# A change to a kernel

A Trainium2 kernel in raw Bass. Each change is traced through the code before it is run; then its result is given, and at the end why.

## The inputs

From the reference program:

~~~python
kernel_name = 'mk_adaln_d2_jaxref_r8_ebb0d4'
~~~

The reference program's inputs, by name, type and shape:

~~~text
L0_attn_x: float32 [4, 1024, 128]
L0_attn_context: float32 [2, 256, 128]
L0_attn_Wqkvu: float32 [512, 128]
L0_attn_bqkvu: float32 [512]
L0_attn_Wout: float32 [128, 128]
L0_attn_bout: float32 [128]
L0_attn_theta: float32 [16, 1, 8]
L0_attn_ln_w: float32 [128]
L0_attn_ln_b: float32 [128]
L0_ffn_Wg: float32 [128, 8]
L0_ffn_bg: float32 [8]
L0_ffn_W1: float32 [8, 128, 512]
L0_ffn_W2: float32 [8, 128, 512]
L0_ffn_W3: float32 [8, 512, 128]
L0_c: float32 [4, 128]
L0_wmod: float32 [128, 768]
L1_attn_Wq: float32 [128, 1024]
L1_attn_bq: float32 [1024]
L1_attn_Wk: float32 [128, 1024]
L1_attn_bk: float32 [1024]
L1_attn_Wv: float32 [128, 1024]
L1_attn_bv: float32 [1024]
L1_attn_Wo: float32 [1024, 128]
L1_attn_bo: float32 [128]
L1_ffn_router_w: float32 [128, 16]
L1_ffn_wg_r: float32 [16, 128, 32]
L1_ffn_wu_r: float32 [16, 128, 32]
L1_ffn_wd_r: float32 [16, 32, 128]
L1_ffn_wg_s: float32 [2, 128, 64]
L1_ffn_wu_s: float32 [2, 128, 64]
L1_ffn_wd_s: float32 [2, 64, 128]
L1_c: float32 [4, 128]
L1_wmod: float32 [128, 768]
~~~

## The kernel

This version passes the check below. Parts that the changes do not touch are left out, as marked.

~~~python
from contextlib import ExitStack
import numpy as np
import concourse.bass as bass
from concourse import mybir
from concourse.alu_op_type import AluOpType as ALU
ACT = mybir.ActivationFunctionType
F32 = mybir.dt.float32
F32R = mybir.dt.float32r
I32 = mybir.dt.int32
AX = mybir.AxisListType
P = 128
B, T, D = 4, 1024, 128
TB = T // P
NT = B * TB
G4 = 4
EPS = 1e-5
E0, H0 = 8, 512
CAP = int(B * T / E0 * 1.25)
ST = CAP // P
NSLOT = E0 * CAP
NH, DH = 16, 64
HD = NH * DH
HG = 4
NG = NH // HG
E1, MR = 16, 32
NS, MS = 2, 64
MB = E1 * MR // P
# ... lines 28 to 42 left out
class Sync:
    def __init__(self, nc, ctx):
        self.nc = nc
        mk = lambda n, e: Engine(n, e, ctx.enter_context(nc.semaphore(f"done_{n}")))
# ... lines 47 to 51 left out
    def mark(self, name, e):
        self.marks[name] = (e, self.turn, e.k, e.base if isinstance(e.base, int) else None)
# ... lines 54 to 67 left out
    def need(self, waiter, *names, apart=False):
        latest = {}
        for name in names:
            if name in self.marks:
                e, v = self.value(name)
                latest[e.name] = max(latest.get(e.name, (e, v)), (e, v), key=lambda x: x[1])
        waits = []
        for e, v in latest.values():
            key = (id(waiter), e.name)
            turn, done = self.waited.get(key, (-1, (0, 0)))
            if turn == self.turn and done >= v:
                continue
            self.waited[key] = (self.turn, v)
            waits.append((e.sem, e.base + v[1] if v[0] else v[1]))
        if apart and any(not isinstance(value, int) for _, value in waits):
            waits = [(sem, value if isinstance(value, int) else waiter.to_reg(value)) for sem, value in waits]
            waiter.wait_ge(next(e.sem for e in self.all if e.eng is waiter), 1)
        for sem, value in waits:
            waiter.wait_ge(sem, value)
    def need_apart(self, waiter, *names):
        self.need(waiter, *names, apart=True)
    def loop(self, first, last, body):
        def counted(n):
            self.turn += 1
            before = [e.k for e in self.all]
            body(n)
            return [e.k - b for e, b in zip(self.all, before)]
        for e in self.all:
            e.base += e.k
            e.k = 0
        got = counted(first)
        for e, g in zip(self.all, got):
            e.per = g
        start = [e.base + g for e, g in zip(self.all, got)]
        with self.nc.Fori(first + 1, last) as n:
            for e, s in zip(self.all, start):
                e.base, e.k = n * e.per + (s - (first + 1) * e.per), 0
            again = counted(n)
            assert again == got, (got, again)
        for e, s in zip(self.all, start):
            e.base, e.k = s + (last - first - 1) * e.per, 0
        self.turn += 1
        for m, (e, turn, k, base) in list(self.marks.items()):
            if turn == self.turn - 1 and base is None:
                self.marks[m] = (e, turn, k - e.per, e.base)
# ... lines 113 to 115 left out
class Kernel:
    def __init__(self, nc, ctx, io):
        self.nc, self.ctx, self.io = nc, ctx, io
        self.mem, self.outer, self.scratch = ctx, [], {}
        self.s = Sync(nc, ctx)
        self.pe, self.act, self.dve, self.pool, self.sp = nc.tensor, nc.scalar, nc.vector, nc.gpsimd, nc.sync
        self.psum = ctx.enter_context(nc.psum_tensor("psum", [P, 8, 512], F32))
        self.bank = [self.psum[:, i, :] for i in range(8)]
        self.dma_sems, self.dma_total = {}, {}
    def sb(self, name, shape, dt=F32):
        return self.mem.enter_context(self.nc.sbuf_tensor(f"sb_{name}", shape, dt))
    def phase(self):
        self.outer.append(self.mem)
        self.mem = ExitStack()
        self.scratch = {}
    def end_phase(self):
        for waiter in (self.pe, self.act, self.dve, self.pool, self.sp):
# ... lines 133 to 137 left out
    def V(self, name, ins):
        self.s.did(name, self.s.dve, ins)
    def S(self, name, ins):
        self.s.did(name, self.s.act, ins)
    def M(self, name, ins):
        self.s.did(name, self.s.pe, ins)
    def GP(self, name, ins):
        self.s.did(name, self.s.pool, ins)
    def load(self, name, out, in_, queue=None):
        sem = self.ctx.enter_context(self.nc.semaphore(f"dma_{name}"))
        self.dma_sems[name] = sem
        self.dma_total[name] = 16
        (queue or self.sp).dma_start(out, in_).then_inc(sem, 16)
    def loaded(self, waiter, *names):
        for name in names:
            waiter.wait_ge(self.dma_sems[name], self.dma_total[name])
    def stats(self, tag, tiles, buf):
        v, need, V = self.dve, self.s.need, self.V
        st, mv, y, h, t, nm = buf
        n = len(tiles)
        for i, x in enumerate(tiles):
            ins = v.bn_stats(st[:, i, :], x)
        V(f"{tag}.st", ins)
        yield DVE, 0.2 * n
        self.s.need_apart(v, f"{tag}.st")
        for i in range(n):
            ins = v.bn_aggr(mv[:, i, :], st[:, i, :])
        V(f"{tag}.mv", ins)
        yield DVE, 0.07 * n
        need(v, f"{tag}.mv")
        V(f"{tag}.v", v.tensor_scalar(t[:, 0:n], mv[:, 0:n, 1], EPS, None, ALU.add))
        V(f"{tag}.h", v.tensor_scalar(h[:, 0:n], mv[:, 0:n, 1], EPS, -0.5, ALU.add, ALU.mult))
        yield DVE, 0.15
        need(v, f"{tag}.v")
        V(f"{tag}.y", v.tensor_scalar(y[:, 0:n].bitcast(I32), t[:, 0:n].bitcast(I32), -0.5, 1597463007.0,
                                      ALU.mult, ALU.add))
        yield DVE, 0.07
        for _ in range(3):
            need(v, f"{tag}.y")
            V(f"{tag}.t", v.tensor_tensor(t[:, 0:n], y[:, 0:n], y[:, 0:n], ALU.mult))
            yield DVE, 0.07
            need(v, f"{tag}.t")
            V(f"{tag}.t", v.tensor_tensor(t[:, 0:n], t[:, 0:n], h[:, 0:n], ALU.mult))
            yield DVE, 0.07
            need(v, f"{tag}.t")
            V(f"{tag}.y", v.scalar_tensor_tensor(y[:, 0:n], t[:, 0:n], 1.5, y[:, 0:n], ALU.add, ALU.mult))
            yield DVE, 0.07
        need(v, f"{tag}.y")
        V(f"{tag}.nm", v.scalar_tensor_tensor(nm[:, 0:n], mv[:, 0:n, 0], -1.0, y[:, 0:n], ALU.mult, ALU.mult))
        yield DVE, 0.07
    def normed(self, name, tag, outs, tiles, buf, *free):
        _, _, y, _, _, nm = buf
        self.s.need_apart(self.act, f"{tag}.nm", *free)
        for i, (out, x) in enumerate(zip(outs, tiles)):
            ins = self.act.activation(out, x, ACT.Identity, scale=y[:, i:i + 1], bias=nm[:, i:i + 1])
        self.S(name, ins)
    def stat_buffers(self, tag, n):
        return (self.sb(f"{tag}_st", [P, n, 6]), self.sb(f"{tag}_mv", [P, n, 2]), self.sb(f"{tag}_y", [P, n]),
                self.sb(f"{tag}_h", [P, n]), self.sb(f"{tag}_t", [P, n]), self.sb(f"{tag}_nm", [P, n]))
    def setup(self):
        nc, io, v, s, pe = self.nc, self.io, self.dve, self.s, self.pe
        need, V, S, M = s.need, self.V, self.S, self.M
        sb = self.sb
        self.X = sb("x", [P, NT, D])
        self.cols = sb("cols", [P, io["cols"].shape[1]])
        self.consts = sb("consts", [P, io["consts"].shape[1]])
        self.rowsb = sb("rows", [P, io["rows"].shape[1]])
        self.mT = [sb(f"mt{i}", [P, 6, B]) for i in range(2)]
# ... lines 206 to 213 stand in the diff
        self.H2 = sb("h2", [P, NT, D])
        self.LG = sb("lg", [P, NT, E0])
        self.l0_route_buffers()
        self.phase()
        self.wmod = sb("wmod", [P, 6 * D])
        self.W0 = sb("w0", [P, 4 * D])
        self.WoT = sb("wo0", [P, D])
        self.load("cols", self.cols[:], io["cols"])
        self.load("consts", self.consts[:], io["consts"])
        self.load("wmod0", self.wmod[:], io["wmod0"], self.act)
        for b in range(B):
            self.load(f"x{b}", self.X[:, b * TB:(b + 1) * TB, :],
                      io["x"][b].rearrange("(c p) d -> p c d", p=P), self.act if b % 2 else self.sp)
            if b == 0:
                self.load("rows", self.rowsb[:], io["rows"].to_broadcast([P, io["rows"].shape[1]]))
                self.load("w0", self.W0[:], io["w0"], self.act)
        self.load("wo0", self.WoT[:], io["wo0"])
        at = 0
        self.c = {}
        for name, w in CONSTS:
            self.c[name] = self.consts[:, at:at + w]
            at += w
        at = 0
        for name, w in COLS:
            self.c[name] = self.cols[:, at:at + w]
            at += w
        at = 0
        for name, w in ROWS:
            self.c[name] = self.rowsb[:, at:at + w]
            at += w
        self.zero = sb("zero", [P, 10 * D])
        self.GP("zero", self.pool.memset(self.zero[:], 0.0))
        self.disp = nc.dram_tensor("disp", [NSLOT, D], F32).ap()
        self.eout = nc.dram_tensor("eout", [NSLOT + 1, D], F32).ap()
        need(self.sp, "zero")
        sem = self.ctx.enter_context(nc.semaphore("dma_zeroed"))
# ... lines 250 to 255 left out
        self.sp.dma_start(self.eout[NSLOT:NSLOT + 1, :], self.zero[0:1, 0:D]).then_inc(sem, 16)
        self.loaded(self.act, "cols")
        S("sc", self.act.activation(self.sc[:], self.c["cT"].rearrange("p (l b) -> p l b", l=2), ACT.Silu))
    def modulations(self, lay):
        v, s, pe, act = self.dve, self.s, self.pe, self.act
        need, V, S, M = s.need, self.V, self.S, self.M
        w, mT, mB = self.wmod, self.mT[lay], self.mB[lay]
# ... lines 263 to 301 left out
    def rotation(self):
        v, s, pe, act = self.dve, self.s, self.pe, self.act
        need, V, S, M = s.need, self.V, self.S, self.M
# ... lines 305 to 341 left out
        for k in range(2):
            for half in range(2):
                bk = self.bank[5 + half]
# ... lines 345 to 353 left out
        sb = self.sb
        self.qT = sb("q_t", [P, NT * P])
        self.uT = sb("u_t", [P, NT * P])
        self.xn = sb("xn", [P, G4, D])
        self.hT = sb("h_t", [P, G4 * P])
# ... lines 359 to 374 left out
    def l0_stats(self, b):
        tiles = [self.X[:, b * TB + i, :] for i in range(TB)]
        at = slice(b * TB, (b + 1) * TB)
# ... lines 378 to 380 left out
    def l0_normed(self, b, half):
        n0 = b * TB + half * G4
        _, _, y, _, _, nm = self.stA
        self.s.need_apart(self.act, f"ln1.{b}", "l0.xT")
        for i in range(G4):
            ins = self.act.activation(self.xn[:, i, :], self.X[:, n0 + i, :], ACT.Identity,
                                      scale=y[:, bass.ds(n0 + i, 1)], bias=nm[:, bass.ds(n0 + i, 1)])
        self.S("l0.xn", ins)
    def l0_keys(self, b, half):
        v, s, pe, act, bank = self.dve, self.s, self.pe, self.act, self.bank
        need, V, S, M = s.need, self.V, self.S, self.M
        n0 = b * TB + half * G4
        sl = tokens(n0, G4)
# ... lines 394 to 401 left out
        S("l0.hT", act.activation(self.hT[:], bank[0], ACT.Identity, scale=at1(self.mT[0][:, 1, :], b),
                                  bias=at1(self.mT[0][:, 0, :], b)))
        yield ACTE, 0.7
        for j, bk in ((0, bank[3]), (1, bank[0])):
# ... lines 406 to 446 left out
        both = bank[5][:, 0:2 * D].rearrange("p (k d) -> p k d", k=2)
# ... lines 448 to 452 left out
        need, v = self.s.need, self.dve
# ... lines 454 to 456 left out
        need, v = self.s.need, self.dve
# ... lines 458 to 461 left out
    def l0_queries(self, b, half):
        v, s, pe, act, bank = self.dve, self.s, self.pe, self.act, self.bank
        need, V, S, M = s.need, self.V, self.S, self.M
        n0 = b * TB + half * G4
        sl = tokens(n0, G4)
# ... lines 467 to 482 left out
    def l0_output(self, b, half):
        v, s, pe, act, bank = self.dve, self.s, self.pe, self.act, self.bank
        need, V, S, M = s.need, self.V, self.S, self.M
        n0 = b * TB + half * G4
        sl = tokens(n0, G4)
# ... lines 488 to 510 left out
    def l0_moe_input(self, b, half):
        v, s, pe, act, bank = self.dve, self.s, self.pe, self.act, self.bank
        need, V, S, M = s.need, self.V, self.S, self.M
        n0 = b * TB + half * G4
        tiles = [self.X[:, n0 + i, :] for i in range(G4)]
# ... lines 516 to 558 left out
    def layer0_attention(self):
# ... lines 560 to 563 left out
        def body(b, first=False, last=False):
            if not first:
                before = [self.l0_output(b - 1, 1), self.l0_moe_input(b - 1, 0)]
            self.together(self.l0_queries(b, 0), *([] if first else before),
                          None if last else self.l0_keys(b + 1, 0),
                          self.l0_route(b - 2) if not isinstance(b, int) or b > 1 else None,
                          self.l0_stats(3) if first else None)
            self.l0_out_weights(b)
            self.together(self.l0_queries(b, 1), self.l0_output(b, 0),
                          None if first else self.l0_moe_input(b - 1, 1),
                          None if last else self.l0_keys(b + 1, 1))
            if not last:
                self.l0_close_state()
# ... lines 577 to 594 left out
        v, need, V = self.dve, self.s.need, self.V
# ... lines 596 to 626 left out
        sb = self.sb
        self.top = [sb(f"top{k}", [P, NT]) for k in range(2)]
        self.oh = [sb(f"oh{k}", [P, TB, E0]) for k in range(2)]
        self.label, self.seq, self.pre, self.rwk = (sb(f"rt_{x}", [P, TB, E0]) for x in ("label", "seq", "pre", "wk"))
# ... lines 631 to 634 left out
    def l0_route(self, b):
        v, s, pe, bank = self.dve, self.s, self.pe, self.bank
        need, V, M = s.need, self.V, self.M
# ... lines 638 to 646 left out
        flat = label[:].rearrange("p n e -> p (n e)")
        at, w = 2 * D, TB * E0
# ... lines 649 to 677 left out
        for k in range(2):
# ... lines 679 to 700 left out
            V(f"r0.slot{k}", v.tensor_copy(self.slot[k][:, bt], sf[:]))
            yield small
    def l0_dispatch(self, b):
        g = self.pool
        self.s.need(g, "r0.slot0", "r0.slot1", "l0.H2")
        if b == 0:
            self.loaded(g, "zeroed")
            self.dma_sems["dispatched"] = self.ctx.enter_context(self.nc.semaphore("dma_dispatched"))
            self.dma_total["dispatched"] = 2 * NT * 16
        for n in range(b * TB, (b + 1) * TB):
            for k in range(2):
                g.indirect_dma_start(out=self.disp, out_offset=bass.IndirectOffsetOnAxis(
                    ap=self.slot[k][:, n:n + 1], axis=0), in_=self.H2[:, n, :], in_offset=None,
                    bounds_check=NSLOT - 1, oob_is_err=False).then_inc(self.dma_sems["dispatched"], 16)
    def l0_weights(self):
        v, s, act = self.dve, self.s, self.act
        need, V, S = s.need, self.V, self.S
        V("r0.d", v.tensor_tensor(self.w0[1][:], self.top[1][:], self.top[0][:], ALU.subtract))
# ... lines 719 to 721 left out
        self.load("wmod1", self.wmod[:], self.io["wmod1"])
# ... lines 723 to 725 left out
        need(v, "r0.w")
        V("r0.w", v.reciprocal(self.w0[0][:], self.w0[0][:]))
        need(v, "r0.w")
        V("r0.w", v.tensor_tensor(self.w0[1][:], self.w0[1][:], self.w0[0][:], ALU.mult))
# ... lines 730 to 737 stand in the diff
        ws = sb("e_ws", [P, 2, 2, 2, H0], F32R)
        hs = sb("e_hs", [P, NB, CAP])
        sg = sb("e_sg", [P, CAP])
        y = sb("e_y", [P, ST, D])
        sem = lambda n: self.ctx.enter_context(nc.semaphore(n))
# ... lines 743 to 748 left out
        def load_weights(e, i):
            sp.dma_start(w12[:, i, 0, :], io["w1"][e]).then_inc(s_w[i], 16)
            sp.dma_start(w12[:, i, 1, :], io["w2"][e]).then_inc(s_w[i], 16)
        def load_w3(e, i):
            sp.dma_start(w3[:, i, :, :], io["w3"][e].rearrange("(m p) d -> p m d", p=P)).then_inc(s_w3[i], 16)
        def load_slots(e, i):
            sp.dma_start(xe[:, i, :, :], self.disp[bass.ds(e * CAP, CAP), :].rearrange("(a p) d -> p a d", p=P)
                         ).then_inc(s_x[i], 16)
        def split_weights(m, use, i):
            cols = slice(m * P, (m + 1) * P)
            act.wait_ge(s_w[i], use * 32)
            need(act, f"e.mm{i}")
            S("e.wh", act.copy(ws[:, i, 0, :, cols], w12[:, i, :, cols]))
            need(v, "e.wh")
            V(f"e.ws{i}", v.tensor_tensor(ws[:, i, 1, :, cols], w12[:, i, :, cols],
                                          ws[:, i, 0, :, cols].bitcast(F32), ALU.subtract))
        def turn_slots(use, i):
            pe.wait_ge(s_x[i], use * 16)
            need(pe, "e.xT")
            for a in range(ST):
                bk, col = (6, a) if a < 4 else (7, 0)
                ins = pe.transpose(bank[bk][:, col * P:(col + 1) * P], xe[:, i, a, :], self.c["ident"])
            M("e.tr", ins)
            s.mark(f"e.tr{i}", s.pe)
# ... lines 773 to 778 left out
        def product(out, w, i, m, cols):
            for k, (wp, xp) in enumerate(((0, 0), (0, 1), (1, 0))):
                ins = pe.matmul(out, ws[:, i, wp, w, m * P:(m + 1) * P], xT[:, i, xp, cols],
                                start=(k == 0), stop=(k == 2))
            return ins
# ... lines 784 to 792 left out
        def body(pair, last=False):
            for i in range(2):
# ... lines 795 to 800 left out
                for m in range(NB):
                    for half in range(2):
# ... lines 803 to 807 left out
                        S(f"e.sg{half}", act.activation(sg[:, cols], bank[2 * half][:, 0:HC], ACT.Silu))
                        need(v, f"e.sg{half}", f"e.mm{i}", "e.down")
                        V(f"e.h{half}", v.tensor_tensor(hs[:, m, cols], bank[2 * half + 1][:, 0:HC], sg[:, cols],
                                                        ALU.mult))
                    if more:
                        split_weights(m, pair + 1 + i, 1 - i)
                if more:
                    turn_slots(pair + 1 + i, 1 - i)
                need(pe, "e.h0", "e.h1")
                pe.wait_ge(s_w3[i], (pair + 1) * 16)
                for a in range(ST):
                    bk, col = (4, a) if a < 4 else (5, 0)
                    need(pe, f"e.y{min(a, 4) // 4}")
                    for m in range(NB):
                        ins = pe.matmul(bank[bk][:, col * P:(col + 1) * P], hs[:, m, a * P:(a + 1) * P],
                                        w3[:, i, m, :], start=(m == 0), stop=(m == NB - 1))
                M("e.down", ins)
                need(act, "e.down")
                if not isinstance(e, int) or e > 0:
                    act.wait_ge(s_y, e * 16)
                S("e.y0", act.copy(y[:, 0:4, :], bank[4].rearrange("p (a d) -> p a d", d=D)))
                S("e.y1", act.copy(y[:, 4, :], bank[5][:, 0:P]))
                if not last:
                    need(sp, "e.down")
                    load_w3(e + 2, i)
                need(sp, "e.y1")
                sp.dma_start(self.eout[bass.ds(e * CAP, CAP), :].rearrange("(a p) d -> p a d", p=P),
                             y[:]).then_inc(s_y, 16)
        s.loop(0, PAIRS - 1, body)
        body(PAIRS - 1, last=True)
        self.dma_sems["experts"], self.dma_total["experts"] = s_y, E0 * 16
        s.mark("experts", s.act)
        for e in (self.sp, self.act, self.dve, self.pe, self.pool):
            e.wait_ge(s_y, E0 * 16)
        self.end_phase()
# ... lines 843 to 848 stand in the diff
        self.Wo = sb("a_wo", [P, HD // P, D])
        self.csQ = sb("a_csq", [P, 2, T])
        self.G = [sb(f"a_g{k}", [P, NT, D]) for k in range(2)]
        self.state = sb("a_state", [P, NG, 2, 2, 2 * (DH + 1)])
        self.load("wq1", self.Wq[:], io["wq1"], self.act)
        self.load("wk1", self.Wk[:], io["wk1"])
        self.load("wv1", self.Wv[:], io["wv1"], self.act)
        self.load("wo1", self.Wo[:], io["wo1"].rearrange("(m p) d -> p m d", p=P))
        self.load("csq", self.csQ[:].rearrange("p k t -> p (k t)"), io["csq"].to_broadcast([P, 2 * T]), self.act)
# ... lines 858 to 873 stand in the diff
        self.Kb = each("kb", [P, HG, DH])
        self.Kr = each("kr", [P, 2, HG, DH])
        self.Va = each("va", [P, HG, DH + 1])
        self.KT = each("kt", [P, 2, P])
        self.Sm = each("sm", [P, 2, 2, P], 2)
        self.den = sb("a_den", [P, HG])
# ... lines 880 to 889 stand in the diff
        self.V("a.init", v.memset(self.state[:], 0.0))
    def a_mix(self, n):
        v, s = self.dve, self.s
        need, V = s.need, self.V
        x, b = self.X[:, n, :], n // TB
        v.wait_ge(self.gathered, n + 1)
        V("a.m", v.tensor_scalar(self.mt1[:], self.G[0][:, n, :], self.w0[0][:, bass.ds(n, 1)], None, ALU.mult))
        yield
        need(v, "a.m")
        V("a.m", v.scalar_tensor_tensor(self.mt1[:], self.G[1][:, n, :], self.w0[1][:, bass.ds(n, 1)], self.mt1[:],
                                        ALU.mult, ALU.add))
        yield
        need(v, "a.m")
        V("a.m", v.tensor_tensor(self.mt1[:], self.mt1[:], self.mB[0][:, b, 5, :], ALU.mult))
        yield
# ... lines 905 to 944 stand in the diff
        w = HG * DH
        need(pe, "a.hT", "a.Qp", "a.KTc")
        for j in range(2):
            ins = pe.matmul(bank[0][:, j * P:(j + 1) * P], self.Wq[:, (2 * g + j) * P:(2 * g + j + 1) * P],
                            self.hT1[:], start=True, stop=True)
        M("a.qmm", ins)
        need(pe, "a.Va")
        pe.matmul(bank[1][:, 0:w], self.hT1[:], self.Wk[:, g * w:(g + 1) * w], start=True, stop=True)
        M("a.kvmm", pe.matmul(bank[1][:, w:2 * w], self.hT1[:], self.Wv[:, g * w:(g + 1) * w],
                              start=True, stop=True))
        need(v, "a.kvmm", f"a.Kr{g}", f"a.KT{g}")
        V("a.Kb", v.tensor_tensor(self.Kb[g][:].rearrange("p h d -> p (h d)"), bank[1][:, 0:w],
                                  self.c["bk1"][:, g * w:(g + 1) * w], ALU.add))
        s.mark(f"a.Kb{g}", s.dve)
# ... lines 959 to 961 left out
        s.mark(f"a.Va{g}", s.dve)
        need(act, "a.qmm", f"a.Qr{g}", f"a.S{g}")
        for j in range(2):
            ins = act.activation(self.Qp[g][:, j, :], bank[0][:, j * P:(j + 1) * P], ACT.Relu,
                                 bias=self.c["bq1"][:, 2 * g + j:2 * g + j + 1])
        S("a.Qp", ins)
        s.mark(f"a.Qp{g}", s.act)
        s.need_apart(act, "a.Kb", f"a.U{g}")
        for k in range(2):
            ins = act.activation(self.Kr[g][:, k, :, :], self.Kb[g][:], ACT.Relu,
                                 scale=self.c[("cos1", "sin1")[k]][:, bass.ds(n, 1)])
        S(f"a.Kr{g}", ins)
    def a_queries(self, n, g):
        v, need = self.dve, self.s.need
        c = n % TB
        need(v, f"a.Qp{g}", f"a.I{g}")
        self.V(f"a.Qr{g}", v.tensor_tensor(self.Qr[g][:], self.Qp[g][:].unsqueeze(1).to_broadcast([P, 2, 2, P]),
                                           self.csQ[:, :, tokens(c, 1)].unsqueeze(2).to_broadcast([P, 2, 2, P]),
# ... lines 980 to 982 left out
        need = self.s.need
# ... lines 984 to 993 left out
        v, s, pe, bank, i = self.dve, self.s, self.pe, self.bank, g % 2
        need = s.need
# ... lines 996 to 1008 left out
        pe, bank, need = self.pe, self.bank, self.s.need
# ... lines 1010 to 1018 left out
    def a_values(self, n, g):
        v, s, pe, bank, i = self.dve, self.s, self.pe, self.bank, g % 2
        need, V, M = s.need, self.V, self.M
        need(pe, f"a.Sm{i}", f"a.Qr{g}", "a.On", "a.state", "a.init")
        w = 2 * (DH + 1)
        for j in range(2):
            pair = bank[4][:, j * w:(j + 1) * w]
            for k in range(2):
                pe.matmul(pair, self.Qr[g][:, k, j, :],
# ... lines 1028 to 1036 left out
        for half in range(2):
            p = slice(half * DH, (half + 1) * DH)
            cols = slice(half * (DH + 1), (half + 1) * (DH + 1))
            st = self.state[p, g, :, :, cols].rearrange("p k j d -> p (k j) d")
            u = self.psum[p, 5:7, :].rearrange("p k (j x) -> p (k j) x", j=2)[:, :, cols]
            ins = v.scalar_tensor_tensor(st, st, self.c["keep"][p, bass.ds(n, 1)], u, ALU.mult, ALU.add)
# ... lines 1043 to 1045 left out
                V("a.den", v.reciprocal(self.den[:], self.den[:]))
        V("a.state", ins)
        need(v, "a.den", f"a.oT{g}")
        V("a.On", v.tensor_tensor(self.O[:, HG * g:HG * (g + 1), :], o4[:, :, 0:DH],
                                  self.den[:].unsqueeze(2).to_broadcast([P, HG, DH]), ALU.mult))
# ... lines 1051 to 1057 stand in the diff
                               self.O[:, 2 * blk:2 * blk + 2, :].rearrange("p h d -> p (h d)"), self.c["ident"])
        self.M(f"a.oT{g}", ins)
        need(act, f"a.oT{g}", "a.Y")
        self.S("a.oTc", act.copy(self.oT1[:, 2 * g:2 * g + 2, :],
                                 self.bank[7][:, 0:2 * P].rearrange("p (j t) -> p j t", j=2)))
# ... lines 1063 to 1069 stand in the diff
        M("a.Y", ins)
        need(v, "a.Y")
        V("a.Yread", v.tensor_tensor(self.yt1[:], bank[7][:, 0:D], self.c["bo1"], ALU.add))
        need(v, "a.Yread")
        V("a.y", v.tensor_tensor(self.yt1[:], self.yt1[:], self.mB[1][:, n // TB, 2, :], ALU.mult))
# ... lines 1075 to 1081 stand in the diff
            for _ in range(count):
                next(pre, None) if pre else None
        if known(2):
            self.a_project(*at(2))
        steps(3)
        if known(0):
            self.a_scores(g)
        if known(1):
            self.a_keys_turned(at(1)[1])
            self.a_queries(*at(1))
# ... lines 1092 to 1102 stand in the diff
        if known(-2):
            self.a_turned(at(-2)[1])
    def l1_attention(self):
        s = self.s
        self.l1_attention_setup()
# ... lines 1108 to 1191 stand in the diff
        oh = [sb(f"m_oh{k}", [P, NT, E1]) for k in range(2)]
        top = [sb(f"m_top{k}", [P, NT]) for k in range(2)]
        z, w1, w2 = (sb(f"m_{x}", [P, NT]) for x in ("z", "w1", "w2"))
# ... lines 1195 to 1201 stand in the diff
        V("m.d2", v.tensor_tensor(w2[:], top[1][:], top[0][:], ALU.subtract))
        need(act, "m.d2")
        act.activation(dl[:], dl[:], ACT.Exp)
        S("m.exp", act.activation(w2[:], w2[:], ACT.Exp))
        need(v, "m.exp")
        V("m.z", v.tensor_reduce(z[:], dl[:], AX.X, ALU.add))
# ... lines 1208 to 1216 left out
        for k, w in enumerate((w1, w2)):
            V(f"m.oh{k}", v.tensor_tensor(oh[k][:], oh[k][:], w[:].unsqueeze(2).to_broadcast([P, NT, E1]), ALU.mult))
        need(v, "m.oh1")
        V("m.cm", v.tensor_tensor(cm[:], oh[0][:], oh[1][:], ALU.add))
        need(v, "m.cm")
        V("m.hi", v.tensor_copy(self.comb[:, :, 0, :], cm[:]))
        need(v, "m.hi")
        V("m.lo", v.tensor_tensor(self.comb[:, :, 1, :], cm[:], self.comb[:, :, 0, :].bitcast(F32), ALU.subtract))
        need(pe, "m.lo")
        for q in range(NT // G4):
            bk = bank[2 + q % 2]
            need(pe, f"m.ct{q % 2}")
            for i in range(G4):
                ins = pe.transpose(bk[0:2 * E1, i * P:(i + 1) * P],
                                   self.comb[:, q * G4 + i, :, :].rearrange("p k e -> p (k e)").bitcast(F32),
                                   self.c["ident"])
# ... lines 1233 to 1271 stand in the diff
        V("m.x", v.tensor_tensor(x, x, self.yo[:], ALU.add))
        need(self.sp, "m.x")
        self.sp.dma_start(self.io["out"].rearrange("b (c p) d -> p (b c) d", p=P)[:, bass.ds(n0, G4), :],
                          x).then_inc(self.stored, 16)
    def build(self):
# ... lines 1277 to 1282 left out
        self.l1_moe()
def build(nc, io):
    with ExitStack() as ctx:
        Kernel(nc, ctx, io).build()
def at1(ap, b):
    return ap[:, bass.ds(b, 1)]
def tokens(n0, count):
    return bass.ds(n0 * P, count * P)
CONSTS = [("ident", P), ("headmask", P), ("upto", P), ("ones", P), ("pos", TB), ("iota8", E0), ("iota16", E1),
          ("cos1", NT), ("sin1", NT), ("keep", NT), ("cosmask", P), ("quarter", 1)]
COLS = [("cT", 2 * B), ("bq", 1), ("bu", 1), ("lnw", 1), ("lnb", 1), ("bq1", NH // 2)]
ROWS = [("theta", D), ("bkv", 2 * D), ("bout", D), ("bg", E0), ("bk1", HD), ("bv1", HD), ("bo1", D)]
def layout(i):
    f = {k: np.asarray(a) for k, a in i.items()}
# ... lines 1297 to 1299 left out
    consts = np.concatenate([
        np.eye(P), (j[:, None] // 8 == j[None, :] // 8), (j[:, None] <= j[None, :]), np.ones((P, P)),
        j[:, None] + P * np.arange(TB)[None, :],
        np.broadcast_to(np.arange(E0)[None, :], (P, E0)), np.broadcast_to(np.arange(E1)[None, :], (P, E1)),
        np.tile(cs.reshape(TB, P).T, (1, B)), np.tile(sn.reshape(TB, P).T, (1, B)),
        np.broadcast_to((np.arange(NT) % TB != 0)[None, :], (P, NT)),
        np.where(j[:, None] <= j[None, :], np.cos(np.pi / (2.0 * T) * (j[None, :] - j[:, None])), 0.0),
        np.full((P, 1), np.pi / 2),
    ], axis=1).astype(np.float32)
# ... lines 1309 to 1312 left out
    ], axis=1)
# ... lines 1314 to 1329 left out
def kernel(**inputs):
# ... lines 1331 to 1333 left out
    arrays, io = {}, {}
    for name, a in layout(inputs).items():
        arrays[f"in_{name}"] = np.ascontiguousarray(a)
        io[name] = nc.dram_tensor(f"in_{name}", a.shape, mybir.dt.from_np(a.dtype), kind="ExternalInput").ap()
    io["out"] = nc.dram_tensor("out", (B, T, D), F32, kind="ExternalOutput").ap()
# ... lines 1339 to 1341 left out
~~~

## The check

Each version is built for the chip and then run in the instruction-level simulator with its race detector on. The run must end, and the outputs must be finite and agree with the reference within bounds. A version can fail by a data race, a semaphore race, a deadlock, NaN or inf, wrong values, a read of memory that it has not written, or a refusal by the build. The simulator fills memory that was never written with NaN and refuses most reads of bytes that still belong to an earlier tile. The race detector takes semaphore waits and drains, with what follows from them, as order. Queue order serves between TensorE's matmuls and transposes, except in the row-tile case below; on another engine it does not order a compute instruction's write after an earlier compute instruction's read, whatever the distance. It also counts as data races, when nothing orders them, two engines on one PSUM bank and 32-partition quadrant, reads included; two matmuls from different row tiles of one tiling mode into one bank and quadrant; and two Pool instructions in which different Q7 cores both read or both write the same 16 partitions, the cores being counted from each operand's start partition. A wait on an engine's compute instruction covers its earlier compute instructions. Most reads of SBUF or PSUM bytes last written under another tensor's name are refused, padding included.

## Change 1, to the kernel above

~~~diff
--- before.py
+++ after.py
@@ -206,8 +206,6 @@
         self.mB = [sb(f"mb{i}", [P, B, 6, D]) for i in range(2)]
         self.w0 = [sb(f"w0_{k}", [P, NT]) for k in range(2)]
         self.slot = [sb(f"slot{k}", [P, NT], I32) for k in range(2)]
-        self.e_w12 = sb("e_w12", [P, 2, 2, H0])
-        self.e_w3 = sb("e_w3", [P, 2, H0 // P, D])
         self.phase()
         self.sc = sb("sc", [P, 2, B])
         self.scB = sb("scb", [P, B, P])
@@ -730,8 +728,9 @@
     def l0_experts(self):
         nc, v, s, pe, act, bank, sp = self.nc, self.dve, self.s, self.pe, self.act, self.bank, self.sp
         need, V, S, M, sb, io = s.need, self.V, self.S, self.M, self.sb, self.io
-        w12, w3 = self.e_w12, self.e_w3
         self.phase()
+        w12 = sb("e_w12", [P, 2, 2, H0])
+        w3 = sb("e_w3", [P, 2, H0 // P, D])
         NB = H0 // P
         xe = sb("e_x", [P, 2, ST, D])
         xT = sb("e_xt", [P, 2, 2, CAP], F32R)
@@ -843,6 +842,8 @@
     def l1_attention_setup(self):
         sb, io, g = self.sb, self.io, self.pool
         self.phase()
+        self.l1_moe_setup()
+        self.phase()
         self.Wq = sb("a_wq", [P, HD])
         self.Wk = sb("a_wk", [P, HD])
         self.Wv = sb("a_wv", [P, HD])
@@ -858,16 +859,16 @@
         ring = [self.ctx.enter_context(self.nc.semaphore(f"dma_gather{k}")) for k in range(4)]
         self.gathered = self.ctx.enter_context(self.nc.semaphore("gathered_tiles"))
         self.loaded(g, "experts")
-        for n in range(NT + len(ring)):
-            done = n - len(ring)
-            if done >= 0:
+        done = 0
+        for n in range(NT):
+            for k in range(2):
+                g.indirect_dma_start(out=self.G[k][:, n, :], out_offset=None, in_=self.eout,
+                                     in_offset=bass.IndirectOffsetOnAxis(ap=self.slot[k][:, n:n + 1], axis=0)
+                                     ).then_inc(ring[n % len(ring)], 16)
+            while done < (n if n < 3 else NT if n == NT - 1 else n + 2 - len(ring)):
                 g.wait_ge(ring[done % len(ring)], 32 * (done // len(ring) + 1))
                 g.sem_inc(self.gathered, 1)
-            if n < NT:
-                for k in range(2):
-                    g.indirect_dma_start(out=self.G[k][:, n, :], out_offset=None, in_=self.eout,
-                                         in_offset=bass.IndirectOffsetOnAxis(ap=self.slot[k][:, n:n + 1], axis=0)
-                                         ).then_inc(ring[n % len(ring)], 16)
+                done += 1
         each = lambda name, shape, count=NG: [sb(f"a_{name}{i}", shape) for i in range(count)]
         self.Qp = each("qp", [P, 2, P])
         self.Qr = each("qr", [P, 2, 2, P])
@@ -880,10 +881,11 @@
         self.O = sb("a_o", [P, NH, DH])
         self.oT1 = sb("a_ot", [P, HD // P, P])
         self.hT1 = sb("a_ht", [P, P])
-        self.xn1 = sb("a_xn", [P, D])
+        self.xn1 = sb("a_xn", [P, 2, D])
+        self.h3 = sb("a_h3", [P, P])
         self.mt1 = sb("a_mt", [P, D])
         self.yt1 = sb("a_yt", [P, D])
-        self.st1 = self.stat_buffers("s1", 1)
+        self.st1 = self.stat_buffers("s1", 2)
         v = self.dve
         for va in self.Va:
             v.memset(va[:], 1.0)
@@ -905,40 +907,70 @@
         need(v, "a.m")
         V("a.m", v.tensor_tensor(x, x, self.mt1[:], ALU.add))
         s.mark("a.mixed", s.dve)
-    def a_pre(self, n):
+    def a_norms(self, tiles):
         v, s = self.dve, self.s
         need, V = s.need, self.V
-        x = self.X[:, n, :]
         st, mv, y, h, t, _ = self.st1
-        s.need_apart(v, "a.mixed")
-        V("a.st", v.bn_stats(st[:, 0, :], x))
+        at = slice(min(tiles), max(tiles) + 1)
+        s.need_apart(v, "a.mixed", "a.x")
+        for i, n in tiles.items():
+            ins = v.bn_stats(st[:, i, :], self.X[:, n, :])
+        V("a.st", ins)
         yield
         s.need_apart(v, "a.st")
-        V("a.mv", v.bn_aggr(mv[:, 0, :], st[:, 0, :]))
+        for i in tiles:
+            ins = v.bn_aggr(mv[:, i, :], st[:, i, :])
+        V("a.mv", ins)
         yield
         need(v, "a.mv")
-        V("a.v", v.tensor_scalar(t[:], mv[:, :, 1], EPS, None, ALU.add))
-        V("a.hh", v.tensor_scalar(h[:], mv[:, :, 1], EPS, -0.5, ALU.add, ALU.mult))
+        V("a.v", v.tensor_scalar(t[:, at], mv[:, at, 1], EPS, None, ALU.add))
+        V("a.hh", v.tensor_scalar(h[:, at], mv[:, at, 1], EPS, -0.5, ALU.add, ALU.mult))
         yield
         need(v, "a.v")
-        V("a.y0", v.tensor_scalar(y[:].bitcast(I32), t[:].bitcast(I32), -0.5, 1597463007.0, ALU.mult, ALU.add))
+        V("a.y0", v.tensor_scalar(y[:, at].bitcast(I32), t[:, at].bitcast(I32), -0.5, 1597463007.0,
+                                  ALU.mult, ALU.add))
         yield
         for _ in range(3):
             need(v, "a.y0", "a.hh")
-            V("a.t", v.scalar_tensor_tensor(t[:], y[:], h[:], y[:], ALU.mult, ALU.mult))
+            V("a.t", v.tensor_tensor(t[:, at], y[:, at], y[:, at], ALU.mult))
             yield
             need(v, "a.t")
-            V("a.y0", v.scalar_tensor_tensor(y[:], t[:], 1.5, y[:], ALU.add, ALU.mult))
+            V("a.t", v.tensor_tensor(t[:, at], t[:, at], h[:, at], ALU.mult))
+            yield
+            need(v, "a.t")
+            V("a.y0", v.scalar_tensor_tensor(y[:, at], t[:, at], 1.5, y[:, at], ALU.add, ALU.mult))
             yield
         need(v, "a.y0", "a.xT")
-        V("a.xn", v.tensor_scalar(self.xn1[:], x, mv[:, 0, 0:1], y[:], ALU.subtract, ALU.mult))
-    def a_ready(self, n):
-        pe, act, b = self.pe, self.act, n // TB
-        self.s.need(pe, "a.xn", "a.Yread", "a.oTc")
-        self.M("a.xT", pe.transpose(self.bank[7][:, 0:P], self.xn1[:], self.c["ident"]))
-        self.s.need_apart(act, "a.xT", "a.kvmm")
-        self.S("a.hT", act.activation(self.hT1[:], self.bank[7][:, 0:P], ACT.Identity,
-                                      scale=at1(self.mT[1][:, 1, :], b), bias=at1(self.mT[1][:, 0, :], b)))
+        for i, n in tiles.items():
+            ins = v.tensor_scalar(self.xn1[:, i, :], self.X[:, n, :], mv[:, i, 0:1], y[:, i:i + 1],
+                                  ALU.subtract, ALU.mult)
+        V("a.xn", ins)
+    BANK7 = ("a.Yread", "a.oTc", "a.hT", "a.h3", "a.lg")
+    def a_ready(self, tiles):
+        pe, act, s = self.pe, self.act, self.s
+        s.need(pe, "a.xn", *self.BANK7)
+        for i in tiles:
+            ins = pe.transpose(self.bank[7][:, i * P:(i + 1) * P], self.xn1[:, i, :], self.c["ident"])
+        self.M("a.xT", ins)
+        if 0 in tiles:
+            b = tiles[0] // TB
+            s.need_apart(act, "a.xT", "a.kvmm")
+            self.S("a.hT", act.activation(self.hT1[:], self.bank[7][:, 0:P], ACT.Identity,
+                                          scale=at1(self.mT[1][:, 1, :], b), bias=at1(self.mT[1][:, 0, :], b)))
+        if 1 in tiles:
+            n = tiles[1]
+            b = n // TB
+            s.need_apart(act, "a.xT", "a.lgmm")
+            for out in (self.h3[:], self.h3T[:, tokens(n, 1)]):
+                ins = act.activation(out, self.bank[7][:, P:2 * P], ACT.Identity,
+                                     scale=at1(self.mT[1][:, 4, :], b), bias=at1(self.mT[1][:, 3, :], b))
+            self.S("a.h3", ins)
+    def a_logits(self, n):
+        pe, v, need = self.pe, self.dve, self.s.need
+        need(pe, *self.BANK7)
+        self.M("a.lgmm", pe.matmul(self.bank[7][:, 2 * P:2 * P + E1], self.h3[:], self.Wr[:], start=True, stop=True))
+        need(v, "a.lgmm")
+        self.V("a.lg", v.tensor_copy(self.lg1[:, n, :], self.bank[7][:, 2 * P:2 * P + E1]))
     def a_project(self, n, g):
         v, s, pe, act, bank = self.dve, self.s, self.pe, self.act, self.bank
         need, V, S, M = s.need, self.V, self.S, self.M
@@ -1051,7 +1083,7 @@
         s.mark(f"a.On{g}", s.dve)
     def a_turned(self, g):
         pe, act, need = self.pe, self.act, self.s.need
-        need(pe, f"a.On{g}", "a.oTc", "a.hT", "a.Yread")
+        need(pe, f"a.On{g}", *self.BANK7)
         for j in range(2):
             blk = 2 * g + j
             ins = pe.transpose(self.bank[7][:, j * P:(j + 1) * P],
@@ -1063,7 +1095,7 @@
     def a_output(self, n):
         v, s, pe, bank = self.dve, self.s, self.pe, self.bank
         need, V, M = s.need, self.V, self.M
-        need(pe, "a.oTc", "a.hT", "a.Yread")
+        need(pe, *self.BANK7)
         for m in range(HD // P):
             ins = pe.matmul(bank[7][:, 0:D], self.oT1[:, m, :], self.Wo[:, m, :], start=(m == 0),
                             stop=(m == HD // P - 1))
@@ -1075,7 +1107,7 @@
         need(v, "a.y")
         x = self.X[:, n, :]
         V("a.x", v.tensor_tensor(x, x, self.yt1[:], ALU.add))
-    def a_step(self, n, g, pre=None, first=0, last=NT * NG):
+    def a_step(self, n, g, pre=None, first=0, last=NT * NG, norms=None):
         at = lambda d: (n + (g + d) // NG, (g + d) % NG)
         known = lambda d: first <= g + d < last
         def steps(count):
@@ -1092,11 +1124,13 @@
         steps(5)
         if known(-1):
             self.a_update(at(-1)[1])
+        if g == 2 and norms and 1 in norms:
+            self.a_logits(norms[1])
         if g == 2 and known(-3):
             self.a_output(n - 1)
-        if g == 1 and pre:
-            steps(20)
-            self.a_ready(n + 1)
+        if g == 1 and norms:
+            steps(30)
+            self.a_ready(norms)
         if known(-1):
             self.a_values(*at(-1))
         steps(3)
@@ -1108,84 +1142,85 @@
         self.loaded(self.pe, "wq1", "wk1", "wv1", "wo1")
         self.loaded(self.dve, "csq")
         s.need(self.act, "mod1")
-        def body(n, first=-NG, last=3 * NG):
-            pre = self.a_pre(n + 1) if last > NG else None
+        def body(n, first=-2 * NG, last=3 * NG):
+            norms = {}
+            if last > NG:
+                norms[0] = n + 1
+            if first < -NG:
+                norms[1] = n - 2
+            chain = self.a_norms(norms)
             mix = self.a_mix(n + 2) if last > 2 * NG else None
             for g in range(NG):
-                self.a_step(n, g, (pre, pre, None, mix)[g], first, last)
-        for _ in self.a_mix(0):
-            pass
-        for _ in self.a_pre(0):
-            pass
-        self.a_ready(0)
-        for _ in self.a_mix(1):
-            pass
+                self.a_step(n, g, (chain, chain, None, mix)[g], first, last, norms)
+        def run(stream):
+            for _ in stream:
+                pass
+        run(self.a_mix(0))
+        run(self.a_norms({0: 0}))
+        self.a_ready({0: 0})
+        run(self.a_mix(1))
         self.a_step(0, -2)
         self.a_step(0, -1)
         body(0, first=0)
-        s.loop(1, NT - 2, body)
+        body(1, first=-NG)
+        s.loop(2, NT - 2, body)
         body(NT - 2, last=2 * NG)
         body(NT - 1, last=NG)
         self.a_step(NT - 1, NG, first=0, last=NG)
         self.a_step(NT - 1, NG + 1, first=0, last=NG)
         self.a_output(NT - 1)
+        for n in (NT - 2, NT - 1):
+            run(self.a_norms({1: n}))
+            self.a_ready({1: n})
+            self.a_logits(n)
         self.end_phase()
-    def l1_moe(self):
-        s = self.s
+    def l1_moe_setup(self):
         io, sb = self.io, self.sb
-        self.phase()
         self.Wgu = sb("m_wgu", [P, 2, (MB + 1) * P])
+        self.Wgus = sb("m_wgus", [P, 2, 2, (MB + 1) * P], F32R)
         self.Wd = sb("m_wd", [P, MB + 1, D])
         self.Wr = sb("m_wr", [P, E1])
-        self.load("wgu", self.Wgu[:], io["wgu"], self.act)
         self.load("wr", self.Wr[:], io["wr"])
+        self.load("wgu", self.Wgu[:], io["wgu"])
         self.load("wd", self.Wd[:], io["wd"].rearrange("(m p) d -> p m d", p=P))
         self.ex_in = sb("m_ex0", [2 * E1, MB * P])
-        self.load("expand", self.ex_in[:], io["expand"], self.act)
-        self.ex = sb("m_ex", [2 * E1, MB * P], F32R)
+        self.load("expand", self.ex_in[:], io["expand"])
         self.h3T = sb("m_h3t", [P, NT * P])
         self.lg1 = sb("m_lg", [P, NT, E1])
-        self.xn3 = sb("m_xn", [P, G4, D])
-        self.hl3 = sb("m_hl", [P, G4, P])
-        self.st3 = self.stat_buffers("s3", G4)
-        self.sg3 = [sb(f"m_sg{k}", [P, G4 * P]) for k in range(2)]
-        self.hd3 = [sb(f"m_hd{k}", [P, G4 * P]) for k in range(MB + 1)]
+    def l1_moe(self):
+        s, sb = self.s, self.sb
+        self.ex = sb("m_ex", [2 * E1, MB * P], F32R)
+        each = lambda name, shape, dt=F32: [sb(f"m_{name}{i}", shape, dt) for i in range(2)]
+        self.sg3 = each("sg", [P, G4 * P])
+        self.hs3 = each("hs", [P, 2, G4 * P], F32R)
+        self.hd3 = each("hd", [P, MB + 1, G4 * P])
         self.comb = sb("m_comb", [P, NT, 2, E1], F32R)
         self.combT = sb("m_combt", [2 * E1, NT * P], F32R)
         self.yo = sb("m_yo", [P, G4, D])
-        self.loaded(self.pe, "wr", "wgu", "wd")
-        s.loop(0, NT // G4, self.m_logits)
+        self.stored = self.ctx.enter_context(self.nc.semaphore("dma_stored"))
+        self.loaded(self.act, "wgu")
+        for w in range(2):
+            self.S("m.wh", self.act.copy(self.Wgus[:, 0, w, :], self.Wgu[:, w, :]))
+        self.m_split(0, 0)
         self.m_routing()
-        self.stored = self.ctx.enter_context(self.nc.semaphore("dma_stored"))
-        s.loop(0, NT // G4, self.m_experts)
-        self.sp.wait_ge(self.stored, NT // G4 * 16)
+        s.need(self.dve, "m.wh")
+        for w in range(2):
+            self.V("m.ws", self.dve.tensor_tensor(self.Wgus[:, 1, w, :], self.Wgu[:, w, :],
+                                                  self.Wgus[:, 0, w, :].bitcast(F32), ALU.subtract))
+        self.loaded(self.pe, "wd")
+        groups = NT // G4
+        def body(pair, last=False):
+            for i in (1, 0):
+                gi = 2 * pair + (1 if i else 2)
+                if last and i == 0:
+                    self.m_down(gi - 1, 1)
+                else:
+                    self.m_experts(gi, i, gi - 1, gi + 1 if not last else None)
+        self.m_experts(0, 0, None, 1)
+        s.loop(0, groups // 2 - 1, body)
+        body(groups // 2 - 1, last=True)
+        self.sp.wait_ge(self.stored, groups * 16)
         self.end_phase()
-    def m_logits(self, gi):
-        v, s, pe, act, bank = self.dve, self.s, self.pe, self.act, self.bank
-        need, V, S, M = s.need, self.V, self.S, self.M
-        b, n0 = gi // (TB // G4), gi * G4
-        tiles = [self.X[:, n0 + i, :] for i in range(G4)]
-        for _ in self.stats("ln5", tiles, self.st3):
-            pass
-        self.normed("m.xn", "ln5", [self.xn3[:, i, :] for i in range(G4)], tiles, self.st3, "m.xT")
-        need(pe, "m.xn", "m.hT")
-        for i in range(G4):
-            ins = pe.transpose(bank[0][:, i * P:(i + 1) * P], self.xn3[:, i, :], self.c["ident"])
-        M("m.xT", ins)
-        self.s.need_apart(act, "m.xT", "m.lgmm")
-        flat = self.hl3[:].rearrange("p n t -> p (n t)")
-        S("m.hT", act.activation(flat, bank[0][:, :], ACT.Identity, scale=at1(self.mT[1][:, 4, :], b),
-                                 bias=at1(self.mT[1][:, 3, :], b)))
-        need(self.pool, "m.hT")
-        self.GP("m.h3", self.pool.tensor_copy(self.h3T[:, tokens(n0, G4)], flat))
-        need(pe, "m.hT", "m.lg")
-        for i in range(G4):
-            ins = pe.matmul(bank[1][:, i * E1:(i + 1) * E1], self.hl3[:, i, :], self.Wr[:], start=True, stop=True)
-        M("m.lgmm", ins)
-        need(v, "m.lgmm")
-        V("m.lg", v.tensor_copy(self.lg1[:, bass.ds(n0, G4), :],
-                                bank[1][:, 0:G4 * E1].rearrange("p (n e) -> p n e", e=E1)))
-        need(act, "m.h3")
     def m_routing(self):
         v, s, pe, act, bank = self.dve, self.s, self.pe, self.act, self.bank
         need, V, S, M, sb = s.need, self.V, self.S, self.M, self.sb
@@ -1195,7 +1230,7 @@
         dl, cm = sb("m_dl", [P, NT, E1]), sb("m_cm", [P, NT, E1])
         self.loaded(v, "expand")
         V("m.ex", v.tensor_copy(self.ex[:], self.ex_in[:]))
-        need(v, "m.lg")
+        need(v, "a.lg")
         for _ in self.top2("t1", self.lg1[:], [o[:] for o in oh], NT, E1, self.c["iota16"], [t[:] for t in top]):
             pass
         V("m.dl", v.tensor_tensor(dl[:], self.lg1[:], top[0][:].unsqueeze(2).to_broadcast([P, NT, E1]), ALU.subtract))
@@ -1233,39 +1268,59 @@
             M("m.ctT", ins)
             need(act, "m.ctT")
             S(f"m.ct{q % 2}", act.copy(self.combT[:, q * G4 * P:(q + 1) * G4 * P], bk[0:2 * E1, :]))
-    def m_experts(self, gi):
+    def m_split(self, gi, i):
+        v, s, act = self.dve, self.s, self.act
+        sl = tokens(gi * G4, G4)
+        s.need(act, f"m.gu{i}")
+        self.S("m.hh", act.copy(self.hs3[i][:, 0, :], self.h3T[:, sl]))
+        s.need(v, "m.hh")
+        self.V(f"m.hl{i}", v.tensor_tensor(self.hs3[i][:, 1, :], self.h3T[:, sl],
+                                           self.hs3[i][:, 0, :].bitcast(F32), ALU.subtract))
+    def m_experts(self, gi, i, before, after):
         v, s, pe, act, bank = self.dve, self.s, self.pe, self.act, self.bank
         need, V, S, M = s.need, self.V, self.S, self.M
+        sl = tokens(gi * G4, G4)
+        hs = self.hs3[i]
+        def product(out, w, blk):
+            for k, (wp, xp) in enumerate(((0, 0), (0, 1), (1, 0))):
+                ins = pe.matmul(out, self.Wgus[:, wp, w, blk * P:(blk + 1) * P], hs[:, xp, :],
+                                start=(k == 0), stop=(k == 2))
+            return ins
+        for j, blk in enumerate([MB] + list(range(MB))):
+            k = j % 2
+            need(pe, f"m.hl{i}", "m.ws", f"m.h{k}")
+            M("m.gate", product(bank[2 * k], 0, blk))
+            M(f"m.gu{i}", product(bank[2 * k + 1], 1, blk))
+            s.mark("m.up", s.pe)
+            if blk < MB:
+                s.need_apart(pe, f"m.hc{k}", "m.ct0", "m.ct1", "m.ex")
+                M("m.ce", pe.matmul(bank[4 + k], self.ex[:, blk * P:(blk + 1) * P], self.combT[:, sl],
+                                    start=True, stop=True))
+            need(act, "m.gate", f"m.h{k}")
+            S(f"m.sg{k}", act.activation(self.sg3[k][:], bank[2 * k], ACT.Silu))
+            hd = self.hd3[i][:, blk, :]
+            need(v, f"m.sg{k}", "m.up", f"m.down{i}")
+            V(f"m.h{k}", v.tensor_tensor(hd, bank[2 * k + 1], self.sg3[k][:], ALU.mult))
+            if blk < MB:
+                need(v, f"m.h{k}", "m.ce")
+                V(f"m.hc{k}", v.tensor_tensor(hd, bank[4 + k], hd, ALU.mult))
+                s.mark(f"m.hd{i}", s.dve)
+            if j == 1 and before is not None:
+                self.m_down(before, 1 - i)
+            if j == 2 and after is not None:
+                self.m_split(after, 1 - i)
+    def m_down(self, gi, i):
+        v, s, pe, bank = self.dve, self.s, self.pe, self.bank
+        need, V, M = s.need, self.V, self.M
         b, n0 = gi // (TB // G4), gi * G4
-        sl = tokens(n0, G4)
-        need(pe, "m.h3", "m.ct0", "m.ct1", "m.ex")
-        order = [MB] + list(range(MB))
-        for j, blk in enumerate(order):
-            i = j % 2
-            need(pe, f"m.h{i}")
-            pe.matmul(bank[2 * i][:, :], self.Wgu[:, 0, blk * P:(blk + 1) * P], self.h3T[:, sl], start=True, stop=True)
-            M(f"m.gu{i}", pe.matmul(bank[2 * i + 1][:, :], self.Wgu[:, 1, blk * P:(blk + 1) * P], self.h3T[:, sl],
-                                    start=True, stop=True))
-            if blk < MB:
-                self.s.need_apart(pe, f"m.hc{i}")
-                M(f"m.ce{i}", pe.matmul(bank[4 + i][:, :], self.ex[:, blk * P:(blk + 1) * P], self.combT[:, sl],
-                                        start=True, stop=True))
-            need(act, f"m.gu{i}", f"m.h{i}")
-            S(f"m.sg{i}", act.activation(self.sg3[i][:], bank[2 * i][:, :], ACT.Silu))
-            hd = self.hd3[blk]
-            need(v, f"m.sg{i}", "m.down")
-            V(f"m.h{i}", v.tensor_tensor(hd[:], bank[2 * i + 1][:, :], self.sg3[i][:], ALU.mult))
-            if blk < MB:
-                need(v, f"m.h{i}", f"m.ce{i}")
-                V(f"m.hc{i}", v.tensor_tensor(hd[:], bank[4 + i][:, :], hd[:], ALU.mult))
-        need(pe, "m.hc0", "m.hc1", "m.y")
-        for i in range(G4):
-            for j, blk in enumerate(order):
-                ins = pe.matmul(bank[6][:, i * P:(i + 1) * P], self.hd3[blk][:, i * P:(i + 1) * P], self.Wd[:, blk, :],
-                                start=(j == 0), stop=(j == MB))
-        M("m.down", ins)
-        need(v, "m.down", "m.x")
-        V("m.y", v.tensor_tensor(self.yo[:], bank[6][:, :].rearrange("p (n d) -> p n d", d=D),
+        need(pe, f"m.hd{i}", "m.y")
+        for t in range(G4):
+            for blk in range(MB + 1):
+                ins = pe.matmul(bank[6][:, t * P:(t + 1) * P], self.hd3[i][:, blk, t * P:(t + 1) * P],
+                                self.Wd[:, blk, :], start=(blk == 0), stop=(blk == MB))
+        M(f"m.down{i}", ins)
+        need(v, f"m.down{i}", "m.x")
+        V("m.y", v.tensor_tensor(self.yo[:], bank[6].rearrange("p (n d) -> p n d", d=D),
                                  rows(self.mB[1][:, b, 5, :], G4), ALU.mult))
         need(v, "m.y")
         x = self.X[:, bass.ds(n0, G4), :]
~~~

### Trace

1. The hunks in order.
 - `e_w12` and `e_w3` leave the outermost level and become tensors of the expert phase.
 - `l1_attention_setup` opens two phases and calls `l1_moe_setup` in the first, so `Wgu`, `Wgus`, `Wd`, `Wr`, `ex_in`, `h3T` and `lg1` live through attention.
 - The gather loop on Pool changes where it waits on `ring` and increments `gathered`.
 - `xn1` and `st1` double, and `h3` is new.
 - `a_pre` becomes `a_norms(tiles)`, and `a_ready(tiles)` uses bank 7 columns 0:256.
 - `a_logits` is new and uses bank 7 columns 256:272 and `Wr`.
 - `BANK7` waits replace three-name lists.
 - `body` gains `norms`, and the loop runs from 2.
 - `m_logits` is removed.
 - `l1_moe` splits weights and activations into F32R pairs, and `m_down` is separated with two sets of `hd3`.

2. Space in attention, in bytes per partition.
 - Outer level: X 16384, cols 80, consts 3076, rows 10784, mT 192, mB 24576, w0 256, slot 256; sum 55604.
 - MoE part: 5120 + 10240 + 2560 + 64 + 2048 + 16384 + 2048 = 38464.
 - Attention: weights 16384, csQ 8192, G 32768, state 8320, Qp 4096, Qr 8192, Kb 4096, Kr 8192, Va 4160, KT 4096, Sm 4096, den 16, O 4096, oT1 4096, hT1 512, xn1 1024, h3 512, mt1 512, yt1 512, statistics 96; sum 113968.
 - The total is 208036, against about 208 KiB usable. It fits by about 4,800 bytes, provided the earlier inner phases are closed, which `build` decides in left-out lines.

3. Do the moved expert weights overwrite bytes still in use? `w12` now sits at the base of the expert phase. Whether the dispatch DMAs out of `H2` are waited for before that depends on left-out lines in `end_phase` and `build`. No finding rests on it.

4. Gather loop by hand. After issuing n=0, the bound is 0. After n=1 it is 1, so tile 0 is waited for (`ring[0]` at 32). After n=2 it is 2; after n=3 it is 1, so nothing happens; after n=4 it is 2; after n=5 it is 3. The issue of n=4 on ring 0 follows the wait for tile 0, n=5 on ring 1 follows tile 1, and n=6 on ring 2 follows tile 2, taken at n=5. At n=31 the bound is 32, so all tiles are counted. Each ring semaphore has one tile in flight, and `gathered` ends at 32.

5. Which tiles does `norms` name? `body(0)` gives {0:1}; `body(1)` has `first=-NG`, so `first < -NG` is false and it gives {0:2}. Trip n=2 gives {0:3, 1:0}, trip 15 gives {0:16, 1:13}, and trip 29 gives {0:30, 1:27}. `body(30)` gives {0:31, 1:28}, `body(31)` gives {1:29}, and the tail does 30 and 31. Every logits tile 0..31 is covered once. Tile n-2 received its `a.x` at g=2 of body n-1, before the chain starts at g=0 of body n.

6. Vector hazards in `a_norms`. The chain has 13 yields, and `steps(30)` exhausts it before `a_ready`. The write of `st` follows a wait on the later of `a.mixed` and `a.x`, which is issued after the previous `a.mv`. In the tail's second run the previous chain already waited on `a.y0`, which is later than that `a.mv`. `mv` is rewritten after the wait on the new `a.st`, which covers the earlier `a.xn`. `xn1` is rewritten after `need(v, "a.y0", "a.xT")`. These close.

7. Bank 7. PE writes in `a_ready`, `a_logits`, `a_turned` and `a_output` each wait for `*self.BANK7`, which names every reader: `a.Yread`, `a.oTc`, `a.hT`, `a.h3`, `a.lg`. Each reader waits for its own PE instruction. No two engines meet there.

8. `a_logits` reads two SBUF operands, `self.h3[:]` and `self.Wr[:]`. `h3` is written by the activations under `a.h3`, and `BANK7` includes `a.h3`, so that operand is ordered. The reverse direction has `need_apart(act, "a.xT", "a.lgmm")`.

9. Who orders `Wr`? Its writer is `self.load("wr", self.Wr[:], io["wr"])` on the SP queue, with its own semaphore `dma_wr`. The removed line was `self.loaded(self.pe, "wr", "wgu", "wd")`. The new code has `self.loaded(self.act, "wgu")` and `self.loaded(self.pe, "wd")`, both after attention. Before attention stands the unchanged `self.loaded(self.pe, "wq1", "wk1", "wv1", "wo1")`. `a_logits` itself waits only on `BANK7`. No printed line waits on `dma_wr` any more, and a left-out line would have had to be changed to add such a wait.

10. Might another wait imply it? PE waits for `wk1` and `wo1`, issued later on the same SP queue. The Trainium skill's DMA page says that completion is not FIFO per issuing engine: a later DMA's full semaphore says nothing of an earlier DMA's other engines, and the orderer is the earlier DMA's own completion semaphore. The act, vector and Pool waits in `BANK7` lead back to `wq1`, `csq`, `ring` and `experts`, never to `wr`. The first read is in trip n=2 at g=2, long after issue, so the bytes have probably landed. The order is still missing.

11. The other new reads of loaded data. `Wgu` is read on Activation after `loaded(act, "wgu")`. Vector reads it after `need(dve, "m.wh")`, which follows from that wait. `Wd` has its own wait on PE, and `ex_in` has `loaded(v, "expand")`. Only `wr` lost its wait.

12. `m_experts` banks. Gate and up go to banks 2k and 2k+1 after `m.h{k}`; Vector's `m.h` comes after `m.sg` and `m.up`, so both readers are covered. Bank 4+k waits for `m.hc{k}`. `hd3[i]` is rewritten after `m.down{i}`, and `m_down` waits for `m.hd{i}`, marked on the last block. `hs3` is rewritten after `m.gu{i}`. The group order 0, then 1,2, up to 7, with the last `m_down(7, 1)`, is complete.

13. Weighing. Tile indices, banks and ring counts hold; space holds on the printed tensors. The fault that stands on every schedule is the matmul in `a_logits` reading `Wr` with nothing waiting for the DMA that wrote it. The forecast is a reported data race between the `wr` load and PE. The chance of a pass lies in the detector taking the later SP loads' waits as covering it.

Verdict before the run: it fails with a data race (chance of passing: 12 in 100).

### Result

The version failed with a data race.

~~~text
PsumBankConflict: PSUM bank conflict (core 0): Activation READ(psum) and the earlier PE WRITE(psum) both use PSUM bank 2, partitions 0-31, and nothing orders them: the earlier instruction is PE instruction #4437 and engine Activation is only synchronized with PE instructions through #4424.
Prior Instruction I-6267 :  PE Matmult out=[dt.float32@psum_set+1024:[[4096, 128], [1, 512]]] in=[dt.float32r@sb_m_hs0_set:[[1024, 128], [1, 512]], dt.float32r@sb_m_wgus_set+1280:[[2560, 128], [1, 128]]] start_tensor_calc=False stop_tensor_calc=True tile_size=(128, 128) tile_position=(0, 0)  update:S[done_pe]++1
Current Instruction I-6242 : ACT TensorCopy wait:S[done_pe]>=1252 out=[dt.float32r@sb_m_combt_set+3072:[[4096, 32], [1, 512]]] in=[dt.float32@psum_set+1024:[[4096, 32], [1, 512]]]  update:S[done_act]++1
~~~

## Trying a fix

The message sets Activation's read of PSUM bank 2 against the PE float32r matmul #4437 into that bank; Activation is synchronized with PE only through #4424. The read writes `m_combt` at offset 3072, which is q=6 in `m_routing`, so `bk` is `bank[2]`. After it, `m_experts(0, 0, None, 1)` starts with block MB at j=0, which has no `m.ce` matmul. At j=1 `product(bank[2 * k], 0, blk)` writes bank 2, while the wait on `m.ct0`, `m.ct1` stands only after both products. The removed `m_experts` had that wait ahead of its first matmul; the moved `need_apart` line set the fault off. Bank 3 with `m.ct1` has the same slip. PE must wait for both before the first group; once, before the loop, serves. `Wr` also gets its own load wait.

~~~diff
--- before.py
+++ after.py
@@ -1140,5 +1140,5 @@
         s = self.s
         self.l1_attention_setup()
-        self.loaded(self.pe, "wq1", "wk1", "wv1", "wo1")
+        self.loaded(self.pe, "wq1", "wk1", "wv1", "wo1", "wr")
         self.loaded(self.dve, "csq")
         s.need(self.act, "mod1")
@@ -1209,4 +1209,5 @@
                                                   self.Wgus[:, 0, w, :].bitcast(F32), ALU.subtract))
         self.loaded(self.pe, "wd")
+        s.need(self.pe, "m.ct0", "m.ct1", "m.ex")
         groups = NT // G4
         def body(pair, last=False):
~~~

Every matmul of `m_experts` now follows both last Activation reads of banks 2 and 3. The producers are issued in `m_routing`, ahead of the wait, so no cycle arises, and the counts there are plain integers outside a loop. No tensor and no increment is added, so space and the loop's count assertion stay. The explicit `wr` wait precedes `a_logits`. The risk is a second fault in the group loop or in left-out lines that the early stop hid. Chance of passing: 82 in 100.

The patched version passed the check.

The run confirms that the new wait closes the reported conflict and that no further fault shows in the check; it was not run on a chip. The patch cures the fault but also orders more: the first block's products into banks 0 and 1 now wait for the last copies too. The added `m.ex` is already covered by the later `m.ws` wait. The `wr` wait went in beside it, so no run shows that it is needed.

## Why change 1 failed

Where an earlier stage reads a PSUM bank on another engine, PE may write the same 32-partition quadrant of that bank only after the last of those reads has finished, whichever columns either touches. The Trainium skill's PSUM page gives the rule per bank and quadrant; the copies read partitions 0 to 31, which the products also write. `m.hl0` and `m.ws` do not follow from the last copies. On a chip the overlap is a real `PSUM_COLLISION`, and an early product can also overwrite values not yet copied to `combT`.

The trace in hindsight. The outcome was forecast rightly, but from a wrong cause: `Wr`, not bank 2. Step 12 is false: "both readers are covered" leaves out the routing copies from banks 2 and 3. Step 13's "Tile indices, banks and ring counts hold" is false for the banks, and its "stands on every schedule" is unsupported for `Wr`. Step 10 stretches the Trainium skill's DMA page, whose case is a later DMA on fewer engines. A later 128-partition load such as `wk1` likely uses all 16, and its strongly ordered increments follow earlier writes of those engines, so it would cover `wr`; "The order is still missing" does not follow. In the failing run PE had passed every `a_logits` matmul by #4437, and the check had reported nothing for `Wr`. The space sum 208036, the 13 yields and the ring counts recount correctly. Steps 2 and 3 lean on left-out lines; the pass settles space and the moved expert weights for the check only.

To carry over. When a wait at the head of a routine is moved down to the operand that needs it, check whether it also guarded PSUM banks: list the last readers of each bank in the preceding stage and find the wait before the first matmul that writes it.
